# Placement of the row-maximum combine and three-part split within the Vector engine's per-unit schedule

A Trainium2 kernel in raw Bass, reviewed for correctness before it was run.

## The reference

~~~python
import numpy as np
import jax
import jax.numpy as jnp
def _softmax(x, axis=-1):
    return jax.nn.softmax(x, axis=axis)
def _gelu(x):
    return jax.nn.gelu(x, approximate=True)
def _silu(x):
    return jax.nn.silu(x)
def _sigmoid(x):
    return jax.nn.sigmoid(x)
def _layernorm(x, axis=-1, eps=1e-05):
    m = jnp.mean(x, axis=axis, keepdims=True)
    v = jnp.var(x, axis=axis, keepdims=True)
    return (x - m) / jnp.sqrt(v + eps)
def _scatter_add(tgt, idx, src, axis=0):
    return tgt.at[idx].add(src)
def _segment_sum(src, seg, n):
    return jax.ops.segment_sum(src, seg, n)
kernel_name = 'mk_xattn_seq_d2_seqx_r8_60ec42'
def setup_inputs(seed: int=0):
    np.random.seed(seed)
    _w = jnp.asarray
    def _rec_inputs():
        import jax
        import jax.numpy as jnp
        _rk = jax.random.key(seed)
        x = -0.0003929 + 0.9999 * jax.random.normal(jax.random.fold_in(_rk, 1), (8, 256, 256), jnp.float32)
        _lenS = 256 - jax.random.randint(jax.random.fold_in(_rk, 7), (8,), 0, max(1, 256 // 4) + 1, jnp.int32)
        _lenS2 = 1601 - jax.random.randint(jax.random.fold_in(_rk, 8), (8,), 0, max(1, 1601 // 4) + 1, jnp.int32)
        _ctx_2048P = jax.random.normal(jax.random.fold_in(_rk, 11), (8, 16, 256), jnp.float32)
        _ctx_2048c = jax.random.dirichlet(jax.random.fold_in(_rk, 511), 0.3 * jnp.ones((16,), jnp.float32), (8, 1601))
        _ctx_2048t = jnp.einsum('bsk,bkd->bsd', _ctx_2048c, _ctx_2048P)
        _ctx_2048t = _ctx_2048t * jax.lax.rsqrt(jnp.mean(jnp.square(_ctx_2048t)) + 1e-12) * 0.953939
        ctx_2048 = -8.57375e-05 + 0.999917 * (_ctx_2048t + 0.3 * jax.random.normal(jax.random.fold_in(_rk, 611), (8, 1601, 256), jnp.float32))
        _validS = jnp.arange(256)[None, :] < _lenS[:, None]
        _validS2 = jnp.arange(1601)[None, :] < _lenS2[:, None]
        _causal = jnp.tril(jnp.ones((256, 256), dtype=bool))
        mask_BxS2_bf1 = jnp.ones((8, 1601), dtype=bool)
        return (x, ctx_2048, mask_BxS2_bf1)
    x, ctx_2048, mask_BxS2_bf1 = _rec_inputs()
    def _L0_xattn_setup():
        import jax, jax.numpy as jnp
        import numpy as np
        HIDDEN = 256
        HEADS = 16
        HEAD_DIM = HIDDEN // HEADS
        LN_EPS = 1e-05
        GATE_INIT = 0.5
        def _layer_norm(x, gamma, beta):
            mu = jnp.mean(x, axis=-1, keepdims=True)
            var = jnp.mean(jnp.square(x - mu), axis=-1, keepdims=True)
            return (x - mu) * jax.lax.rsqrt(var + LN_EPS) * gamma + beta
        key = jax.random.key(seed)
        ks = jax.random.split(key, 8)
        B, T_TEXT, T_AUDIO = (4, 256, 1500)
        s = 0.02
        return {'hidden_states': jax.random.normal(ks[0], (B, T_TEXT, HIDDEN), jnp.float32), 'audio_kv': jax.random.normal(ks[1], (B, T_AUDIO, HIDDEN), jnp.float32), 'audio_attention_mask': jnp.ones((B, T_AUDIO), dtype=bool), 'Wq': jax.random.normal(ks[2], (HIDDEN, HIDDEN), jnp.float32) * s, 'Wk': jax.random.normal(ks[3], (HIDDEN, HIDDEN), jnp.float32) * s, 'Wv': jax.random.normal(ks[4], (HIDDEN, HIDDEN), jnp.float32) * s, 'Wo': jax.random.normal(ks[5], (HIDDEN, HIDDEN), jnp.float32) * s, 'ln_gamma': jnp.ones((HIDDEN,), jnp.float32), 'ln_beta': jnp.zeros((HIDDEN,), jnp.float32), 'gate': jnp.array([GATE_INIT], jnp.float32)}
    _L0_xattn_all = _L0_xattn_setup()
    _L0_xattn_in = {k: v for k, v in _L0_xattn_all.items() if k in ('Wq', 'Wk', 'Wv', 'Wo', 'ln_gamma', 'ln_beta', 'gate')}
    del _L0_xattn_all
    def _L1_xattn_setup():
        import jax, jax.numpy as jnp
        import numpy as np
        D = 256
        H = 16
        HD = D // H
        INNER = 4 * D
        EPS = 1e-05
        def layer_norm(x, w, b):
            mu = jnp.mean(x, axis=-1, keepdims=True)
            var = jnp.mean(jnp.square(x - mu), axis=-1, keepdims=True)
            return (x - mu) * jax.lax.rsqrt(var + EPS) * w + b
        key = jax.random.key(seed)
        ks = jax.random.split(key, 12)
        B, LQ, LK = (4, 128, 256)
        std = 0.02
        inp = {'hidden_states': jax.random.normal(ks[0], (B, LQ, D), jnp.float32), 'encoder_hidden_states': jax.random.normal(ks[1], (B, LK, D), jnp.float32), 'encoder_attention_mask': jnp.ones((B, LK), dtype=bool), 'ln1_w': jnp.ones((D,), jnp.float32), 'ln1_b': jnp.zeros((D,), jnp.float32), 'q_w': jax.random.normal(ks[2], (D, D), jnp.float32) * std, 'q_b': jnp.zeros((D,), jnp.float32), 'k_w': jax.random.normal(ks[3], (D, D), jnp.float32) * std, 'k_b': jnp.zeros((D,), jnp.float32), 'v_w': jax.random.normal(ks[4], (D, D), jnp.float32) * std, 'v_b': jnp.zeros((D,), jnp.float32), 'cproj_w': jax.random.normal(ks[5], (D, D), jnp.float32) * std, 'cproj_b': jnp.zeros((D,), jnp.float32), 'ln2_w': jnp.ones((D,), jnp.float32), 'ln2_b': jnp.zeros((D,), jnp.float32), 'fc_w': jax.random.normal(ks[6], (D, INNER), jnp.float32) * std, 'fc_b': jnp.zeros((INNER,), jnp.float32), 'proj_w': jax.random.normal(ks[7], (INNER, D), jnp.float32) * std, 'proj_b': jnp.zeros((D,), jnp.float32)}
        return inp
    _L1_xattn_all = _L1_xattn_setup()
    _L1_xattn_in = {k: v for k, v in _L1_xattn_all.items() if k in ('ln1_w', 'ln1_b', 'q_w', 'q_b', 'k_w', 'k_b', 'v_w', 'v_b', 'cproj_w', 'cproj_b', 'ln2_w', 'ln2_b', 'fc_w', 'fc_b', 'proj_w', 'proj_b')}
    del _L1_xattn_all
    return {'x': x, 'ctx_2048': ctx_2048, 'mask_BxS2_bf1': mask_BxS2_bf1, 'L0_xattn_Wq': _L0_xattn_in['Wq'], 'L0_xattn_Wk': _L0_xattn_in['Wk'], 'L0_xattn_Wv': _L0_xattn_in['Wv'], 'L0_xattn_Wo': _L0_xattn_in['Wo'], 'L0_xattn_ln_gamma': _L0_xattn_in['ln_gamma'], 'L0_xattn_ln_beta': _L0_xattn_in['ln_beta'], 'L0_xattn_gate': _L0_xattn_in['gate'], 'L1_xattn_ln1_w': _L1_xattn_in['ln1_w'], 'L1_xattn_ln1_b': _L1_xattn_in['ln1_b'], 'L1_xattn_q_w': _L1_xattn_in['q_w'], 'L1_xattn_q_b': _L1_xattn_in['q_b'], 'L1_xattn_k_w': _L1_xattn_in['k_w'], 'L1_xattn_k_b': _L1_xattn_in['k_b'], 'L1_xattn_v_w': _L1_xattn_in['v_w'], 'L1_xattn_v_b': _L1_xattn_in['v_b'], 'L1_xattn_cproj_w': _L1_xattn_in['cproj_w'], 'L1_xattn_cproj_b': _L1_xattn_in['cproj_b'], 'L1_xattn_ln2_w': _L1_xattn_in['ln2_w'], 'L1_xattn_ln2_b': _L1_xattn_in['ln2_b'], 'L1_xattn_fc_w': _L1_xattn_in['fc_w'], 'L1_xattn_fc_b': _L1_xattn_in['fc_b'], 'L1_xattn_proj_w': _L1_xattn_in['proj_w'], 'L1_xattn_proj_b': _L1_xattn_in['proj_b']}
def reference(x, ctx_2048, mask_BxS2_bf1, L0_xattn_Wq, L0_xattn_Wk, L0_xattn_Wv, L0_xattn_Wo, L0_xattn_ln_gamma, L0_xattn_ln_beta, L0_xattn_gate, L1_xattn_ln1_w, L1_xattn_ln1_b, L1_xattn_q_w, L1_xattn_q_b, L1_xattn_k_w, L1_xattn_k_b, L1_xattn_v_w, L1_xattn_v_b, L1_xattn_cproj_w, L1_xattn_cproj_b, L1_xattn_ln2_w, L1_xattn_ln2_b, L1_xattn_fc_w, L1_xattn_fc_b, L1_xattn_proj_w, L1_xattn_proj_b):
    import jax
    import jax.numpy as jnp
    def _L0_xattn_ref(hidden_states, audio_kv, audio_attention_mask, Wq, Wk, Wv, Wo, ln_gamma, ln_beta, gate):
        import jax, jax.numpy as jnp
        import numpy as np
        HIDDEN = 256
        HEADS = 16
        HEAD_DIM = HIDDEN // HEADS
        LN_EPS = 1e-05
        GATE_INIT = 0.5
        def _layer_norm(x, gamma, beta):
            mu = jnp.mean(x, axis=-1, keepdims=True)
            var = jnp.mean(jnp.square(x - mu), axis=-1, keepdims=True)
            return (x - mu) * jax.lax.rsqrt(var + LN_EPS) * gamma + beta
        B, Tt, D = hidden_states.shape
        Ta = audio_kv.shape[1]
        scale = HEAD_DIM ** (-0.5)
        a = _layer_norm(audio_kv, ln_gamma, ln_beta)
        Q = (hidden_states @ Wq.T).reshape(B, Tt, HEADS, HEAD_DIM).transpose(0, 2, 1, 3)
        K = (a @ Wk.T).reshape(B, Ta, HEADS, HEAD_DIM).transpose(0, 2, 1, 3)
        V = (a @ Wv.T).reshape(B, Ta, HEADS, HEAD_DIM).transpose(0, 2, 1, 3)
        scores = jnp.einsum('bhtd,bhsd->bhts', Q, K) * scale
        mask = audio_attention_mask[:, None, None, :]
        scores = jnp.where(mask, scores, jnp.float32(-jnp.inf))
        attn = jax.nn.softmax(scores, axis=-1)
        out = jnp.einsum('bhts,bhsd->bhtd', attn, V)
        out = out.transpose(0, 2, 1, 3).reshape(B, Tt, D)
        out = out @ Wo.T
        return hidden_states + jnp.tanh(gate) * out
    def _L1_xattn_ref(hidden_states, encoder_hidden_states, encoder_attention_mask, ln1_w, ln1_b, q_w, q_b, k_w, k_b, v_w, v_b, cproj_w, cproj_b, ln2_w, ln2_b, fc_w, fc_b, proj_w, proj_b):
        import jax, jax.numpy as jnp
        import numpy as np
        D = 256
        H = 16
        HD = D // H
        INNER = 4 * D
        EPS = 1e-05
        def layer_norm(x, w, b):
            mu = jnp.mean(x, axis=-1, keepdims=True)
            var = jnp.mean(jnp.square(x - mu), axis=-1, keepdims=True)
            return (x - mu) * jax.lax.rsqrt(var + EPS) * w + b
        B, LQ, _ = hidden_states.shape
        LK = encoder_hidden_states.shape[1]
        residual = hidden_states
        x = layer_norm(hidden_states, ln1_w, ln1_b)
        q = (x @ q_w + q_b).reshape(B, LQ, H, HD).transpose(0, 2, 1, 3)
        k = (encoder_hidden_states @ k_w + k_b).reshape(B, LK, H, HD).transpose(0, 2, 1, 3)
        v = (encoder_hidden_states @ v_w + v_b).reshape(B, LK, H, HD).transpose(0, 2, 1, 3)
        scale = 1.0 / np.sqrt(HD).astype(np.float32)
        scores = jnp.einsum('bhqd,bhkd->bhqk', q, k) * scale
        mask = encoder_attention_mask[:, None, None, :]
        mask_value = jnp.finfo(scores.dtype).min
        scores = jnp.where(mask, scores, mask_value)
        attn = jax.nn.softmax(scores, axis=-1)
        out = jnp.einsum('bhqk,bhkd->bhqd', attn, v)
        out = out.transpose(0, 2, 1, 3).reshape(B, LQ, D)
        out = out @ cproj_w + cproj_b
        hidden = out + residual
        residual = hidden
        y = layer_norm(hidden, ln2_w, ln2_b)
        y = jax.nn.gelu(y @ fc_w + fc_b, approximate=True)
        y = y @ proj_w + proj_b
        return residual + y
    x = _L0_xattn_ref(x, ctx_2048, mask_BxS2_bf1, L0_xattn_Wq, L0_xattn_Wk, L0_xattn_Wv, L0_xattn_Wo, L0_xattn_ln_gamma, L0_xattn_ln_beta, L0_xattn_gate)
    x = _L1_xattn_ref(x, ctx_2048, mask_BxS2_bf1, L1_xattn_ln1_w, L1_xattn_ln1_b, L1_xattn_q_w, L1_xattn_q_b, L1_xattn_k_w, L1_xattn_k_b, L1_xattn_v_w, L1_xattn_v_b, L1_xattn_cproj_w, L1_xattn_cproj_b, L1_xattn_ln2_w, L1_xattn_ln2_b, L1_xattn_fc_w, L1_xattn_fc_b, L1_xattn_proj_w, L1_xattn_proj_b)
    return x
_drawn_inputs = setup_inputs
def setup_inputs(seed=0):
    import zlib
    import numpy as np
    out = dict(_drawn_inputs(seed))
    spreads = {'L0_xattn_ln_gamma': (1.0, 0.6),
     'L0_xattn_ln_beta': (0.0, 0.8),
     'L1_xattn_ln1_w': (1.0, 0.6),
     'L1_xattn_ln1_b': (0.0, 0.8),
     'L1_xattn_q_b': (0.0, 0.8),
     'L1_xattn_k_b': (0.0, 0.8),
     'L1_xattn_v_b': (0.0, 0.267),
     'L1_xattn_cproj_b': (0.0, 0.1),
     'L1_xattn_ln2_w': (1.0, 0.6),
     'L1_xattn_ln2_b': (0.0, 0.8),
     'L1_xattn_fc_b': (0.0, 0.1),
     'L1_xattn_proj_b': (0.0, 0.1)}
    factors = {'L0_xattn_Wq': 8.0, 'L0_xattn_Wk': 8.0, 'L1_xattn_q_w': 8.0, 'L1_xattn_k_w': 8.0}
    for name, (base, spread) in spreads.items():
        noise = np.random.default_rng([zlib.crc32(name.encode()), seed]).standard_normal(out[name].shape)
        drawn = base * np.exp(spread * noise) if base else spread * noise
        out[name] = jnp.asarray(drawn.astype(out[name].dtype))
    for name, factor in factors.items():
        out[name] = (out[name] * factor).astype(out[name].dtype)
    return out
~~~

## The kernel before

This version passed the check below.

Parts that the change does not touch are left out, as marked.

~~~python
from contextlib import ExitStack
import concourse.bass as bass
from concourse import mybir
F32 = mybir.dt.float32
BF16 = mybir.dt.bfloat16
ALU = mybir.AluOpType
ACT = mybir.ActivationFunctionType
AX = mybir.AxisListType
P = 128
B, T, S, D, H, DH, FF = 8, 256, 1601, 256, 16, 16, 1024
NT = -(-S // P)
LAST = S - (NT - 1) * P
FULL = (NT - 1) * P
CH = D // P
TT = T // P
HG = 4
NG = H // HG
VW = DH + 1
FT = FF // P
PARTS = ((0, 0), (0, 1), (1, 0), (1, 1), (0, 2), (2, 0))
RP = len(PARTS) * DH
RA = RP + 1
RB = RA + 3
CW = 401
CS = 400
LN_EPS = 1e-5
MASKED = -3.0e38
GELU_A, GELU_B = 0.7978845608028654, 0.044715
UNITS = NG * NT
LOOPS = 6
DOUBLES = ({6, 7, 12, 15, 17, 23, 28, 33, 39, 41, 45, 51},
           {5, 7, 12, 14, 19, 23, 25, 30, 37, 40, 44, 49})
EARLY = 6
# ... lines 34 to 36 left out
MAXIMA_AT = {9: ("MX", 1), 22: ("MX", 2), 35: ("MX", 3), 48: ("MX", 4)}
# ... lines 38 to 52 left out
APPLY_AT = {0: 0, 1: 1, 4: 2, 5: 3, 7: 4, 8: 5, 11: 6}
STATS_AT = {31: 0, 32: 1, 34: 2, 36: 3, 38: 4, 40: 5, 44: 6}
CTX_LOAD_AT = (43, 15)
CTX_PARTS = 4
CTX_STEP = 2
FIRST = ([("XT",)] + [("T", k) for k in range(7)] + [("K", 0, c) for c in range(4)]
         + [("Q",), ("K", 1, 0), ("K", 1, 1), ("MX", NG), ("K", 1, 2), ("K", 1, 3)])
FIRST_VALUES_AFTER = ("Q",)
FIRST_CHUNKS = {("MX", NG): range(16), ("K", 1, 2): range(16, 19), ("K", 1, 3): range(19, 16 + EARLY)}
SETUP_FIRST, SETUP_STEPS = 6, 14
FETCH_AT = (24, 37, 41)
class Block:
# ... lines 65 to 83 left out
    def outstanding(self, piece):
# ... lines 85 to 90 left out
        return min(at - n, 2)
    def group(self, g):
        return 4 * self.n + g
    def split(self, o):
# ... lines 95 to 105 left out
ORDER = {-1: (0, 0, None, 0), 0: (0, 1, None, 0), 1: (1, 0, 0, 0), 2: (0, 2, 0, 1), 3: (1, 1, 1, 0),
# ... lines 107 to 145 left out
def build(nc, x, ctx, mask, Wq0, Wk0, Wv0, Wo0, gamma0, beta0, gate, ln1_w, ln1_b, q_w, q_b, k_w, k_b, v_w, v_b,
          o_w, o_b, ln2_w, ln2_b, fc_w, fc_b, pj_w, pj_b, out):
    scr_k = nc.dram_tensor("scr_k", [CH, 3, P, S], BF16, kind="Internal").ap()
    scr_q = nc.dram_tensor("scr_q", [3, CH, P, T], BF16, kind="Internal").ap()
    scr_mask = nc.dram_tensor("scr_mask", [B, S], BF16, kind="Internal").ap()
    scr_ones = nc.dram_tensor("scr_ones", [P, 3 * 8], BF16, kind="Internal").ap()
    scr_vb = nc.dram_tensor("scr_vb", [D], F32, kind="Internal").ap()
    scr_row = nc.dram_tensor("scr_row", [2, D], F32, kind="Internal").ap()
    es = ExitStack()
    with es:
        def sb(name, shape, dt=F32):
            return es.enter_context(nc.sbuf_tensor(name, shape, dt))
        def sem(name):
            return es.enter_context(nc.semaphore(name))
# ... lines 160 to 213 left out
        p_sc = es.enter_context(nc.psum_tensor("p_sc", [P, 2, 512], F32))
        p_mx = es.enter_context(nc.psum_tensor("p_mx", [P, 2, 2, 512], F32))
        p_acc = es.enter_context(nc.psum_tensor("p_acc", [P, 512], F32))
        p_misc = es.enter_context(nc.psum_tensor("p_misc", [P, 512], F32))
# ... lines 218 to 286 left out
        LOADED, RAW_LOADED = 16 * (7 + 5 + 2 * HG + 3), 16 * 6
# ... lines 288 to 319 left out
        def _(sp):
# ... lines 321 to 411 left out
            def maxima_move(blk, g):
                G = blk.group(g)
# ... lines 414 to 492 left out
        def _(pool):
# ... lines 494 to 550 left out
            def visit(blk):
                units = range(UNITS) if blk.attends else [-1] + [u for u in blk.at]
                if blk.n0 == 16:
                    output(blk.group(0) - 1, NG - 1)
                for u in units:
                    piece = blk.at.get(u)
# ... lines 557 to 579 left out
                    if blk.attends and u % NT == 1 and (blk.n0 > 0 or u >= NT):
                        output(blk.group(u // NT) - 1, (u // NT - 1) % NG)
                    if piece and piece[0] in ("K", "Q"):
                        split_low(blk, piece)
            walk(visit)
        @block.scalar
        def _(act):
# ... lines 587 to 630 left out
                    if k == 0 and blk.n0 >= 1:
                        act.wait_ge(weighed, UNITS * blk.n)
                    rows = tile_rows(2 * k)
                    js = slice(2 * k, min(2 * k + 2, NT))
                    nj = js.stop - js.start
                    act.activation(dst[0:rows, js, :, 0:DH],
                                   res[0:rows, 0:D * nj].rearrange("p (j h d) -> p j h d", j=nj, h=H),
                                   ACT.Copy).then_inc(misc_saved, 1)
                elif kind in ("XT", "HT"):
                    act.activation((y if kind == "XT" else x_t)[:, :, :].rearrange("p c t -> p (c t)"), res,
                                   ACT.Copy).then_inc(misc_saved, 1)
                elif kind == "FC":
                    k, b = piece[1], blk.post_b
                    zk, _ = gelu_buffers(blk, k)
                    if k and blk.attends:
                        act.wait_ge(gelu_ready, 4 * b + k)
                    for a in range(2):
                        f = 2 * k + a
                        ins = act.activation(zk[:, a, :], res[:, T * a:T * a + T], ACT.Identity,
                                             bias=fcbias[:, f:f + 1])
                    ins.then_inc(misc_saved, 1)
            def square(blk, k):
                zk, tk = gelu_buffers(blk, k)
                act.wait_ge(misc_saved, blk.misc(("FC", k)) + 1)
                act.activation(tk, zk, ACT.Square).then_inc(square_ready, 1)
            def tanh(blk, k):
                _, tk = gelu_buffers(blk, k)
                act.wait_ge(cube_ready, 4 * blk.post_b + k + 1)
                act.activation(tk, tk, ACT.Tanh, scale=GELU_A * GELU_B).then_inc(tanh_ready, 1)
            def exps(blk, u):
                j, rows = u % NT, tile_rows(u % NT)
                for half in range(2):
                    k = 104 * blk.n + 2 * u + half
                    act.wait_ge(scores_ready, k + 1)
                    if half == 0 and (blk.n0 > 0 or u >= 2):
                        act.wait_ge(weighed, UNITS * blk.n + u - 1)
                    act.activation(prob[0:rows, u % 2, 2 * half:2 * half + 2, :].rearrange("p h t -> p (h t)"),
                                   p_sc[0:rows, half, :], ACT.Exp).then_inc(exp_done, 1)
            def save_sums(G, through):
                act.wait_ge(weighed, through)
                if G:
                    act.wait_ge(den_step, 2 * G - 1)
                act.activation(o_raw[:, :], p_acc[:, 0:T], ACT.Copy).then_inc(acc_saved, 1)
            def visit(blk):
                units = range(UNITS) if blk.attends else list(blk.at)
                if blk.n0 == 16:
                    save_sums(blk.group(0) - 1, UNITS * blk.n)
                for u in units:
                    if blk.attends:
                        exps(blk, u)
                    if blk.attends and u % NT == 0 and (blk.n0 > 0 or u):
                        g = u // NT
                        save_sums(blk.group(g) - 1, UNITS * blk.n + u)
                    piece = blk.at.get(u)
                    if blk.attends:
                        for k in gelu_steps(blk, u, 2):
                            tanh(blk, k)
                        for k in gelu_steps(blk, u, 0):
                            square(blk, k)
                    if piece and piece[0] not in ("MX", "WO", "PJ"):
                        save_piece(blk, piece)
                    if blk.n0 < 0 and piece == FIRST_VALUES_AFTER:
                        for k in range(NT // 2 + 1):
                            act.wait_ge(first_values, k + 1)
                            js = tile_pair(k)
                            rows = tile_rows(js[0])
                            act.activation(vals[0][0:rows, js[0]:js[-1] + 1, :, 0:DH],
                                           p_mx[0:rows, k // 2 % 2, k % 2, 0:D * len(js)].rearrange(
                                               "p (j h d) -> p j h d", j=len(js), h=H),
                                           ACT.Copy).then_inc(first_values_saved, 1)
                    if not blk.attends and piece:
                        for k in gelu_steps(blk, u, 0):
                            square(blk, k)
                        for k in gelu_steps(blk, u, 2):
                            tanh(blk, k)
                    if blk.n0 < 0 and piece == ("K", 1, 1):
                        act.wait_ge(loaded, LOADED)
                        act.activation(tgate, tgate, ACT.Tanh).then_inc(gate_ready, 1)
            walk(visit)
        @block.vector
        def _(dve):
            dve.memset(p_acc[:, :], 0.0).then_inc(dve_step, 1)
            dve.wait_ge(raw_loaded, RAW_LOADED)
            dve.wait_ge(const_made, 5)
            dve.tensor_copy(raw_o.rearrange("p c g q d -> p (c g q) d")[:, :, 0:DH],
                            raw_wo.rearrange("p c (h d) -> p (c h) d", d=DH)).then_inc(w_padded, 1)
            dve.wait_ge(mask_in, 16)
            for src, dst in ((mask_u[:, 0:FULL].rearrange("b (p j) -> b j p", j=NT - 1),
                              mask_h[:, 0:FULL].rearrange("b (j p) -> b j p", j=NT - 1)),
                             (mask_u[:, FULL:S], mask_h[:, FULL:S])):
                ins = dve.tensor_scalar(dst, src, -1.0, -MASKED, ALU.add, ALU.mult)
            ins.then_inc(mask_made, 1)
            scale = float(DH) ** -0.5
            def fold_first():
                dve.wait_ge(bias_summed, 1)
                dve.tensor_copy(kbias[0], p_misc[:, 0:2]).then_inc(bias_saved, 1)
                dve.memset(qbias[0], 0.0).then_inc(bias_saved, 1)
                dve.tensor_copy(cols[:, 39:41], p_misc[:, 2:4]).then_inc(bias_saved, 1)
                dve.wait_ge(w_saved, 3)
                for c in range(CH):
                    for w in (wk[0], wv[0]):
                        dve.tensor_scalar(w[:, c, :], w[:, c, :], c_g0[:, c:c + 1], None, ALU.mult
                                          ).then_inc(folded, 1)
                    dve.tensor_scalar(wq[0][:, c, :], wq[0][:, c, :], scale, None, ALU.mult).then_inc(folded, 1)
            def read_shifts():
                dve.wait_ge(loaded, LOADED)
                dve.wait_ge(bias_summed, 2)
                dve.tensor_tensor(qbias[1], p_acc[:, T:T + 2], qbias[1], ALU.add).then_inc(bias_saved, 1)
                dve.tensor_tensor(fcbias, p_acc[:, T + 2:T + 10], fcbias, ALU.add).then_inc(bias_saved, 1)
                dve.wait_ge(bias_saved, 5)
                dve.tensor_scalar(qbias[1], qbias[1], scale, None, ALU.mult).then_inc(folded, 1)
                dve.wait_ge(row_summed, 1)
                dve.tensor_copy(bias_row[:, 0, :], p_sc[0:1, 0, 0:D]).then_inc(row_saved, 1)
                dve.tensor_tensor(bias_row[:, 1, :], p_sc[0:1, 1, 0:D], hid[0:1, 0, :], ALU.add
                                  ).then_inc(row_saved, 1)
            def fold_second():
                for c in range(CH):
                    dve.tensor_scalar(wq[1][:, c, :], wq[1][:, c, :], c_w1[:, c:c + 1], scale, ALU.mult, ALU.mult
                                      ).then_inc(folded, 1)
                    dve.tensor_scalar(wfc[:, c, :], wfc[:, c, :], c_w2[:, c:c + 1], None, ALU.mult
                                      ).then_inc(folded, 1)
            def reduce_chunk(blk, g, c):
                k = 16 * blk.group(g) + c
                dve.wait_ge(chunk_ready, k + 1)
                dve.tensor_reduce(maxes[:, c:c + 1], p_mx[:, c % 2, :, 0:CW], AX.XY, ALU.max).then_inc(chunk_done, 1)
                if c == 15:
                    split_maxima(blk.group(g))
            def split_maxima(G):
                dve.wait_ge(chunk_done, 16 * (G + 1))
                dve.tensor_reduce(neg_max[:, :], maxes[:, :].rearrange("p (a b) -> p a b", b=2), AX.X, ALU.max,
                                  negate=True).then_inc(max_step, 1)
                dve.wait_ge(max_step, 4 * G + 1)
                dve.tensor_copy(max_parts[:, 0, :], neg_max[:, :]).then_inc(max_step, 1)
                dve.wait_ge(max_step, 4 * G + 2)
                dve.tensor_tensor(neg_max[:, :], neg_max[:, :], max_parts[:, 0, :], ALU.subtract).then_inc(max_step, 1)
                dve.wait_ge(max_step, 4 * G + 3)
                dve.tensor_copy(max_parts[:, 1, :], neg_max[:, :]).then_inc(max_step, 1)
                dve.wait_ge(max_step, 4 * G + 4)
                dve.tensor_tensor(max_parts[:, 2, :], neg_max[:, :], max_parts[:, 1, :], ALU.subtract
                                  ).then_inc(max_split, 1)
            def divide(G, g, step):
                if step == 0:
                    dve.wait_ge(acc_saved, G + 1)
                    if G:
                        dve.wait_ge(o_scaled, G)
                    dve.transpose(o_tr[:, :], o_raw[:, :]).then_inc(den_step, 1)
                elif step == 1:
                    dve.wait_ge(den_step, 2 * G + 1)
                    dve.reciprocal(o_rec[:, :], o_tr[:, :].rearrange("p (c d) -> p c d", d=32)[:, :, DH]
                                   ).then_inc(den_step, 1)
                elif g % 2:
                    dve.wait_ge(o_scaled, G + 1)
                    dve.transpose(o_t[:, g // 2, :], o_pair[:, :]).then_inc(o_ready, 1)
            def ctx_stat_tiles(blk, js, ahead):
                if js[0] == 0:
                    dve.wait_ge(ctx_in, 16 * (CTX_PARTS + 1) * (blk.n + 1 + ahead))
                    if blk.n0 < 0:
                        dve.wait_ge(const_made, 1)
                for j in js:
                    ins = dve.bn_stats(st[:, j, :], ctxn[:, j, :])
                if js[-1] == NT - 1:
                    ins.then_inc(ctx_stats, 1)
            def ctx_var_all(b):
                hold(dve, ctx_stats, b + 1)
                for j in range(NT):
                    ins = dve.bn_aggr(mv[:, j, :], st[:, j, :])
                ins.then_inc(ctx_var, 1)
            def ln_rows(k, src, b):
                for t in range(TT):
                    ins = dve.bn_stats(st2[:, t, :], src[:, t, :])
                ins.then_inc(ln_stats[k], 1)
                hold(dve, ln_stats[k], b + 1)
                for t in range(TT):
                    ins = dve.bn_aggr(mv2[:, t, :], st2[:, t, :])
                ins.then_inc(ln_var[k], 1)
            def ln_apply(k, src, b):
                dve.wait_ge(ln_rstd[k], b + 1)
                for t in range(TT):
                    ins = dve.tensor_scalar(normed[:, t, :], src[:, t, :], mv2[:, t, 0:1], rstd2[:, t:t + 1],
                                            ALU.subtract, ALU.mult)
                ins.then_inc(ln_done[k], 1)
            def do_piece(blk, piece):
                kind, m, res = piece[0], blk.misc(piece), bank(blk, piece)
                if kind == "MX":
                    dve.wait_ge(misc_ready, m + 1)
                    if blk.n0 >= 0:
                        dve.wait_ge(max_in, 48 * blk.group(piece[1]))
                    dve.tensor_copy(max_rows[:, :], res[0:24, 0:P // 2].bitcast(BF16)).then_inc(misc_saved, 1)
                elif kind in ("K", "Q"):
                    o = split_no(piece)
                    s, (ps, left) = blk.split(o), split_space(blk, o)
                    bias = kbias[blk.prep][:, piece[1]:piece[1] + 1] if kind == "K" else None
                    w = chunk_cols(piece[2]) if kind == "K" else 512
                    dve.wait_ge(high_ready, s + 1)
                    if blk.split_ever(o):
                        dve.wait_ge(low_ready, s - 1)
                    if kind == "K":
                        dve.scalar_tensor_tensor(out=left[:, 0:w], in0=res[:, 0:w], scalar=bias,
                                                 in1=ps[:, 0, 0:w], op0=ALU.add, op1=ALU.subtract
                                                 ).then_inc(misc_saved, 1)
                    else:
                        for c in range(CH):
                            cs = slice(T * c, T * c + T)
                            ins = dve.scalar_tensor_tensor(out=left[:, cs], in0=res[:, cs],
                                                           scalar=qbias[blk.prep][:, c:c + 1],
                                                           in1=ps[:, 0, cs], op0=ALU.add, op1=ALU.subtract)
                        ins.then_inc(misc_saved, 1)
                    dve.wait_ge(misc_saved, m + 1)
                    dve.tensor_copy(ps[:, 1, 0:w], left[:, 0:w]).then_inc(mid_ready, 1)
                elif kind == "WO":
                    t, b = piece[1], blk.post_b
                    dve.wait_ge(misc_ready, m + 1)
                    if blk.post == 0:
                        if t == 0 and blk.n0 != 1:
                            dve.wait_ge(kept, b)
                        if blk.n0 == 1:
                            dve.wait_ge(gate_ready, 1)
                        dve.scalar_tensor_tensor(out=x1[:, t, :], in0=res[:, 0:D], scalar=tgate,
                                                 in1=xin[1 - blk.par][:, t, :], op0=ALU.mult, op1=ALU.add
                                                 ).then_inc(misc_saved, 1)
                    else:
                        if t == 0:
                            dve.wait_ge(kept, b + 1)
                        dve.tensor_tensor(hid[:, t, :], res[:, 0:D], kept_at(blk, None)[:, t, :], ALU.add
                                          ).then_inc(misc_saved, 1)
                        if t == 1:
                            dve.wait_ge(misc_saved, m + 1)
                            ln_rows(1, hid, b)
                elif kind == "PJ":
                    t, b = piece[1], blk.post_b
                    dve.wait_ge(misc_ready, m + 1)
                    if t == 0:
                        dve.wait_ge(hid_biased, b + 1)
                        if blk.n0 == 16:
                            dve.wait_ge(y_out, 16 * b)
                    dve.scalar_tensor_tensor(out=y[:, t, :], in0=res[:, 0:D], scalar=0.5, in1=hid[:, t, :],
                                             op0=ALU.mult, op1=ALU.add).then_inc(misc_saved, 1)
            def visit(blk):
                if not blk.attends and blk.prep == 0:
                    ctx_stat_tiles(blk, range(NT), 1)
                    ctx_var_all(blk.prep_b)
                    fold_first()
                    ctx_apply(dve, blk, range(NT))
                if blk.n0 == 16:
                    for step in range(3):
                        divide(blk.group(0) - 1, NG - 1, step)
                for u in (range(UNITS) if blk.attends else list(blk.at)):
                    piece = blk.at.get(u)
                    cs = unit_chunks(blk, u)
                    if blk.attends and piece and piece[0] == "MX":
                        do_piece(blk, piece)
                    for g, c in cs:
                        reduce_chunk(blk, g, c)
                    divides = blk.attends and (blk.n0 > 0 or u >= NT)
                    if divides and u % NT in (1, 3):
                        divide(blk.group(u // NT) - 1, (u // NT - 1) % NG, (u % NT + 1) // 2)
                    if blk.n0 == 0:
                        if u <= 6:
                            ctx_stat_tiles(blk, tile_pair(u), 1)
                        if u == 6:
                            ctx_var_all(blk.prep_b)
                    if blk.n0 in (1, 3) and u in STATS_AT:
                        ctx_stat_tiles(blk, tile_pair(STATS_AT[u]), 2)
                    if blk.n0 in (1, 3) and u == max(STATS_AT) + 1:
                        ctx_var_all(next_prep_b(blk))
                    if blk.post == 1 and (u == 8 if blk.attends else piece == ("HT",)):
                        ln_apply(1, hid, blk.post_b)
                    if blk.prep == 1 and u == 10:
                        if blk.post == 1:
                            dve.wait_ge(ln_done[1], blk.post_b + 1)
                        else:
                            dve.wait_ge(misc_saved, blk.misc(("WO", 1)) + 1)
                        ln_rows(0, x1, blk.prep_b)
                    if blk.prep == 1 and u == 13:
                        if blk.post == 1:
                            dve.wait_ge(misc_saved, blk.misc(("HT",)) + 1)
                        ln_apply(0, x1, blk.prep_b)
                    if not blk.attends:
                        for k in gelu_steps(blk, u, 1):
                            zk, tk = gelu_buffers(blk, k)
                            dve.wait_ge(square_ready, 4 * blk.post_b + k + 1)
                            dve.scalar_tensor_tensor(out=tk, in0=tk, scalar=1.0 / GELU_B, in1=zk,
                                                     op0=ALU.add, op1=ALU.mult).then_inc(cube_ready, 1)
                        for k in gelu_steps(blk, u, 3):
                            zk, tk = gelu_buffers(blk, k)
                            dve.wait_ge(tanh_ready, 4 * blk.post_b + k + 1)
                            dve.scalar_tensor_tensor(out=g_t[:, 2 * k:2 * k + 2, :], in0=tk, scalar=1.0, in1=zk,
                                                     op0=ALU.add, op1=ALU.mult).then_inc(gelu_ready, 1)
                    if piece and piece[0] in ("K", "Q", "WO", "PJ") or blk.n0 < 0 and piece[0] == "MX":
                        do_piece(blk, piece)
                        if blk.n0 < 0 and piece[0] == "MX":
                            read_shifts()
                    if blk.n0 == 0 and u == 8:
                        fold_second()
                    if divides and u % NT == 0:
                        divide(blk.group(u // NT) - 1, (u // NT - 1) % NG, 0)
            walk(visit)
        @block.tensor
        def _(pe):
            mm = nc.tensor.matmul
            pe.wait_ge(const_made, 4)
            pe.wait_ge(dve_step, 1)
            pe.wait_ge(raw_loaded, RAW_LOADED)
            for k, dst in ((1, p_sc[:, 0, :]), (2, p_sc[:, 1, :]), (0, p_mx[:, 0, 0, :])):
                for ci in range(CH):
                    for co in range(CH):
                        ins = nc.tensor.transpose(dst[:, D * ci + P * co:D * ci + P * co + P],
                                                  raw_qkv[k][:, co, P * ci:P * ci + P], ident[:, :])
                ins.then_inc(w_turned, 1)
            pe.wait_ge(w_padded, 1)
            for k, dst in enumerate((p_mx[:, 0, 1, :], p_mx[:, 1, 0, :])):
                for g in range(2):
                    for ce in range(CH):
                        ins = nc.tensor.transpose(
                            dst[:, D * g + P * ce:D * g + P * ce + P],
                            raw_o[:, ce, 2 * k + g, :, :].rearrange("p q d -> p (q d)"), ident[:, :])
                ins.then_inc(w_turned, 1)
            def shifts(into, jobs):
                for w, shift, col, nm in jobs:
                    for m in range(nm):
                        for c in range(CH):
                            ins = mm(into[:, col + m:col + m + 1], w[:, c, P * m:P * m + P], shift[:, c:c + 1],
                                     start=(c == 0), stop=(c == CH - 1))
                ins.then_inc(bias_summed, 1)
            pe.wait_ge(w_saved, 2)
            shifts(p_misc, [(wk[0], c_b0, 0, CH), (wv[0], c_b0, 2, CH)])
            pe.wait_ge(bias_saved, 3)
            pe.wait_ge(folded, 3 * CH)
            def second_setup(step):
                if step == 0:
                    pe.wait_ge(misc_saved, make_block(-1, 0).misc(("MX", NG)))
                    pe.wait_ge(loaded, LOADED)
                if step < CH + FT:
                    w, shift, col, m = (wq[1], c_b1, 0, step) if step < CH else (wfc, c_b2, CH, step - CH)
                    for c in range(CH):
                        ins = mm(p_acc[:, T + col + m:T + col + m + 1], w[:, c, P * m:P * m + P], shift[:, c:c + 1],
                                 start=(c == 0), stop=(c == CH - 1))
                    if step == CH + FT - 1:
                        ins.then_inc(bias_summed, 1)
                    return
                if step == CH + FT:
                    pe.wait_ge(vb_moved, 16 * 5)
                    pe.wait_ge(w_saved, 5)
                l, k = (step - CH - FT) // 2, step % 2
                for g in (2 * k, 2 * k + 1):
                    ins = mm(p_sc[0:1, l, 0:D], vb_pad[l][:, g:g + 1], wo[l][:, g, :],
                             start=(g == 0), stop=(g == NG - 1))
                if step == SETUP_STEPS - 1:
                    ins.then_inc(row_summed, 1)
            def first_value_tiles(blk, k):
                if k == 0:
                    pe.wait_ge(w_saved, 5)
                if k >= 4:
                    pe.wait_ge(first_values_saved, k - 3)
                for j in tile_pair(k):
                    r, o = tile_rows(j), D * (j % 2)
                    for c in range(CH):
                        ins = mm(p_mx[0:r, k // 2 % 2, k % 2, o:o + D], ctxt[:, j, c, 0:r], wv[blk.prep][:, c, :],
                                 start=(c == 0), stop=(c == CH - 1))
                ins.then_inc(first_values, 1)
            def mm4(into, weights, moving, start, stop):
                rows = weights.shape[-1]
                for r0 in range(0, rows, P // 4):
                    r1 = min(r0 + P // 4, rows)
                    ins = mm(into[r0:r1, :], weights[:, r0:r1], moving, start=start, stop=stop)
                return ins
            def scores(blk, u, half):
                g, j = u // NT, u % NT
                rows = tile_rows(j)
                k = 104 * blk.n + 2 * u + half
                if blk.n0 > 0 or u:
                    pe.wait_ge(exp_done, k - 1)
                elif half == 0:
                    pe.wait_ge(misc_saved, blk.misc0)
                    pe.wait_ge(row_saved, 2)
                    pe.wait_ge(const_made, 13)
                if half == 0 and j == 0:
                    pe.wait_ge(max_in, 48 * (blk.group(g) + 1))
                for q in range(2):
                    h = HG * g + 2 * half + q
                    ins = mm4(p_sc[0:rows, half, T * q:T * q + T], kst[0:RB, h, P * j:P * j + rows],
                              qst[0:RB, h, :], start=True, stop=True)
                ins.then_inc(scores_ready, 1)
            def chunk(blk, g, c):
                k = 16 * blk.group(g) + c
                if blk.n0 >= 0 or g > NG or c >= 2:
                    pe.wait_ge(chunk_done, k - 1)
                elif c == 0:
                    pe.wait_ge(ones_in, 32)
                    pe.wait_ge(first_values_saved, NT // 2 + 1)
                at, gg = (blk.n + 1, g - NG) if g >= NG else (blk.n, g)
                if c == 0:
                    pe.wait_ge(k_in[gg], 112 * (at + 1))
                    pe.wait_ge(q_in[gg], 96 * (at + 1))
                h, t, half = HG * gg + c // 4, c // 2 % 2, c % 2
                for w in range(2):
                    s0 = 2 * CS * half + CS * w
                    ins = mm4(p_mx[:, c % 2, w, 0:CW], qst[0:RA, h, P * t:P * t + P], kst[0:RA, h, s0:s0 + CW],
                              start=True, stop=True)
                ins.then_inc(chunk_ready, 1)
            def weigh(par, units_before, G, u, first):
                g, j = u // NT, u % NT
                rows = tile_rows(j)
                pe.wait_ge(exp_done, 2 * units_before + 2)
                if j == 0 and not first:
                    pe.wait_ge(acc_saved, G)
                for q in range(HG):
                    h = HG * g + q
                    ins = mm(p_acc[32 * q:32 * q + VW, 0:T],
                             vals[par][0:rows, j, h, :], prob[0:rows, u % 2, q, :],
                             start=(j == 0), stop=(j == NT - 1))
                ins.then_inc(weighed, 1)
            def do_piece(blk, piece):
                kind, m, res = piece[0], blk.misc(piece), bank(blk, piece)
                before = m - blk.outstanding(piece)
                if blk.n0 >= 0 or before:
                    pe.wait_ge(misc_saved, before)
                if kind == "T":
                    k = piece[1]
                    js = range(2 * k, min(2 * k + 2, NT))
                    if blk.prep == 0:
                        pe.wait_ge(ctx_normed, NT * blk.prep_b + js[-1] + 1)
# ... lines 1053 to 1095 left out
                elif kind == "WO":
                    t = piece[1]
                    pe.wait_ge(o_ready, blk.group(0) // 2)
                    pe.wait_ge(rows_placed, 128)
                    mm4(res[:, 0:D], ones_row[0:1, :], bias_row[0:1, blk.post, :], start=True, stop=False)
# ... lines 1101 to 1115 left out
                elif kind == "MX":
                    pe.wait_ge(max_split, blk.group(piece[1]) + 1)
                    ins = nc.tensor.transpose(res[0:24, 0:P // 2].bitcast(BF16),
                                              max_parts[:, :, :].rearrange("p k a -> p (k a)"), ident_h[:, :])
# ... lines 1120 to 1122 left out
            def visit(blk):
                for u in (range(UNITS) if blk.attends else list(blk.at)):
                    piece = blk.at.get(u)
                    cs = unit_chunks(blk, u)
                    if blk.attends:
                        scores(blk, u, 0)
                        if piece and piece[0] == "MX":
                            do_piece(blk, piece)
                        if cs:
                            chunk(blk, *cs[0])
                        scores(blk, u, 1)
                        if len(cs) > 1:
                            chunk(blk, *cs[1])
                        if piece and piece[0] != "MX":
                            do_piece(blk, piece)
# ... lines 1138 to 1140 left out
                        else:
                            weigh(blk.par, UNITS * blk.n + u - 1, blk.group((u - 1) // NT), u - 1,
                                  blk.n0 == 0 and u == 1)
                    elif blk.n0 == 16 and u == list(blk.at)[0]:
                        weigh_last_of_before(blk)
                    if not blk.attends:
                        if blk.n0 < 0 and piece == ("MX", NG):
                            for step in range(SETUP_FIRST):
                                second_setup(step)
                        for g, c in cs:
                            chunk(blk, g, c)
                            if g == NG and 1 <= c <= SETUP_STEPS - SETUP_FIRST:
# ... lines 1153 to 1160 left out
_INS = ['x', 'ctx_2048', 'mask_BxS2_bf1', 'L0_xattn_Wq', 'L0_xattn_Wk', 'L0_xattn_Wv', 'L0_xattn_Wo',
# ... lines 1162 to 1165 left out
def kernel(**inputs):
# ... lines 1167 to 1172 left out
    for name in _INS:
# ... lines 1174 to 1177 left out
        args.append(nc.dram_tensor(f"in_{name}_dram", a.shape, _mybir.dt.from_np(a.dtype), kind="ExternalInput").ap())
    args.append(nc.dram_tensor("out_0_dram", (B, T, D), F32, kind="ExternalOutput").ap())
# ... lines 1180 to 1183 left out
~~~

## The change

The last step of each head group's maxima combines 16 chunk maxima into negated row maxima and splits them into three bf16 parts, using a chain of five short Vector instructions with waits between them. The change takes this chain out of `reduce_chunk` and issues it at the end of the unit whose chunks include number 15. The unit's LayerNorm steps and PSUM evacuations then go first, so the misc bank is released sooner. The arithmetic, the semaphores and their counts stay as they were.

~~~diff
--- before.py
+++ after.py
@@ -752,10 +752,8 @@
             def reduce_chunk(blk, g, c):
                 k = 16 * blk.group(g) + c
                 dve.wait_ge(chunk_ready, k + 1)
                 dve.tensor_reduce(maxes[:, c:c + 1], p_mx[:, c % 2, :, 0:CW], AX.XY, ALU.max).then_inc(chunk_done, 1)
-                if c == 15:
-                    split_maxima(blk.group(g))
             def split_maxima(G):
                 dve.wait_ge(chunk_done, 16 * (G + 1))
                 dve.tensor_reduce(neg_max[:, :], maxes[:, :].rearrange("p (a b) -> p a b", b=2), AX.X, ALU.max,
                                   negate=True).then_inc(max_step, 1)
@@ -923,8 +921,11 @@
                     if blk.n0 == 0 and u == 8:
                         fold_second()
                     if divides and u % NT == 0:
                         divide(blk.group(u // NT) - 1, (u // NT - 1) % NG, 0)
+                    for g, c in cs:
+                        if c == 15:
+                            split_maxima(blk.group(g))
             walk(visit)
         @block.tensor
         def _(pe):
             mm = nc.tensor.matmul
~~~

## The check

The check is the build for the chip, then a run in the instruction-level simulator with its race detector on. The run must end, and the outputs must be finite and agree with the reference within bounds. The ways it can end:

A. it passes
B. a data race: two accesses to the same memory (SBUF, PSUM or DRAM) that nothing orders, a PSUM bank conflict among them
C. a semaphore race: a wait that different increments can meet, or an increment or clear that is not ordered with a wait and can change what the wait sees
D. deadlock or hang: instructions wait on each other for ever, whether the build finds the cycle, the simulator stops, or the run times out
E. NaN or inf turns up in an output or on the way
F. wrong values: finite, but they differ from the reference by more than the check allows
G. a read of memory that was never written or still holds another tile's data, or an access out of bounds
H. the build refuses the kernel: no space, an operand or instruction that the hardware rules do not allow, or a check of the builder such as low-precision accumulation
I. the chip stops the program with an error

## The review, before the run

**What moves.** `split_maxima(G)` is the only code shown that increments `max_split`, and it runs in the Vector queue. It used to follow the reduction of chunk 15 directly. It now follows everything else in the unit, including `do_piece(blk, piece)`. The question is whether anything the Vector engine waits for between the two places needs `max_split`.

**Attending blocks.**
- PE runs an "MX" piece after `scores(blk, u, 0)` and before the unit's chunks. Vector runs it before its reductions.
- So the split an MX piece needs must come from an earlier unit, and moving it within that unit is harmless.
- The other Vector waits there include `high_ready`, `low_ready`, `misc_ready` for WO or PJ, `acc_saved`, `o_scaled` and the LayerNorm semaphores. In the code shown, none of these depends on that unit's split.

**Opening block (`blk.n0 < 0`): the place deserving the least trust.**
- `FIRST_CHUNKS = {("MX", NG): range(16), ...}` puts chunks 0 to 15 in the same unit as the piece `("MX", NG)`. PE's loop confirms it with `if g == NG and 1 <= c <= SETUP_STEPS - SETUP_FIRST`, which spreads eight setup steps over these chunks.
- `group(g)` is `4 * self.n + g`, so with n = -1 the group is G = 0. This is the first split of the run.

Vector's order in this unit is now:
1. `reduce_chunk` for c = 0..15, bringing `chunk_done` to 16.
2. `blk.n0 < 0 and piece[0] == "MX"` holds, so `do_piece` starts with `dve.wait_ge(misc_ready, m + 1)`.
3. `read_shifts()`.
4. The new loop, where c == 15 calls `split_maxima(0)` and its last instruction increments `max_split` to 1.

PE's order is six setup steps, the 16 chunks with eight more setup steps, then its MX piece. That piece waits with `pe.wait_ge(max_split, blk.group(piece[1]) + 1)`, which is `max_split >= 1`. Only after it does PE transpose `max_parts` into the misc bank and let `misc_ready` reach m + 1.

Vector therefore waits at step 2 for PE's transpose, while PE waits for step 4. `max_split` is 0 and no earlier split exists to satisfy it. `misc_ready` counts pieces in PE order, so a later piece cannot supply the missing count either. The two engines hold each other for ever. ScalarE then stalls at the next K piece, and attention never begins.

In the old order, step 4 came between steps 1 and 2, which is why the previous version finished.

**Could another failure come first?**
- Everything before this point is unchanged: weight turning, bias folding, context tiles, the K and Q pieces, and the 16 chunks.
- The 16 chunks on PE do not need the split. From chunk 2 on, each waits `chunk_done >= k - 1`, and Vector still reduces them all.
- `second_setup(0)` waits for earlier pieces to be saved and for `loaded`. Its later steps wait for `vb_moved` and `w_saved`, neither of which is touched.

**Other checks.**
- `maxes` reuse: this unit stops at c = 15, so no chunk of the next group overwrites `maxes[:, 0]` before the combine. In attending blocks, a unit holding chunk 15 and the next group's chunk 0 would now overwrite it. The unit assignment is not fully visible, and the run does not get that far.
- `max_step` thresholds 4G+1 to 4G+4 still match four increments per call.
- `split_maxima` is called once per group, as before, so totals are unchanged.
- Shapes, dtypes, PSUM banks and allocations are unchanged, so a build refusal or uninitialised read has no new source.
- Numerics are unchanged.

Chances: A 3%, B 1%, C 1%, D 93%, E 0%, F 1%, G 1%, H 0%, I 0%.

Forecast: D.

## The result

The version deadlocked.

~~~text
DeadlockException: Deadlock detected!
simulate(): machine quiescent with 20 timeline(s) still parked — deadlock:
  core 0 I-13729: parked on DeviceAcquire { device: Engine { engine: PE, component: WAIT_STAGE }, role: OTHER, parts: DeviceParts { mask: 65535, mode: 0 } }
  core 0 I-13729: parked on SemWait { wait: SyncWait { sync_type: semaphore, id: 131, ant_name: Some("max_split"), wait_mode: sem_ge_imm, wait_value: Some(1), wait_reg: None }, receive_overhead_ns: 29 }
  core 0 I-13732: parked on DeviceAcquire { device: Engine { engine: PE, component: WAIT_STAGE }, role: OTHER, parts: DeviceParts { mask: 65535, mode: 0 } }
  core 0 I-148: parked on SemWait { wait: SyncWait { sync_type: semaphore, id: 136, ant_name: Some("misc_saved"), wait_mode: sem_ge_imm, wait_value: Some(16), wait_reg: None }, receive_overhead_ns: 0 }
  core 0 I-2342: parked on SemWait { wait: SyncWait { sync_type: semaphore, id: 138, ant_name: Some("mid_ready"), wait_mode: sem_ge_imm, wait_value: Some(8), wait_reg: None }, receive_overhead_ns: 35 }
  core 0 I-2344: parked on DeviceAcquire { device: Engine { engine: Pool, component: WAIT_STAGE }, role: OTHER, parts: DeviceParts { mask: 65535, mode: 0 } }
  core 0 I-2346: parked on DeviceAcquire { device: Engine { engine: Pool, component: WAIT_STAGE }, role: OTHER, parts: DeviceParts { mask: 65535, mode: 0 } }
  core 0 I-2348: parked on DeviceAcquire { device: Engine { engine: Pool, component: WAIT_STAGE }, role: OTHER, parts: DeviceParts { mask: 65535, mode: 0 } }
  core 0 I-2350: parked on DeviceAcquire { device: Engine { engine: Pool, component: WAIT_STAGE }, role: OTHER, parts: DeviceParts { mask: 65535, mode: 0 } }
  core 0 I-2351: parked on DeviceAcquire { device: Engine { engine: Pool, component: WAIT_STAGE }, role: OTHER, parts: DeviceParts { mask: 65535, mode: 0 } }
  core 0 I-2352: parked on DeviceAcquire { device: Engine { engine: Pool, component: WAIT_STAGE }, role: OTHER, parts: DeviceParts { mask: 65535, mode: 0 } }
  core 0 I-2353: parked on DeviceAcquire { device: Engine { engine: Pool, component: WAIT_STAGE }, role: OTHER, parts: DeviceParts { mask: 65535, mode: 0 } }
  core 0 I-2354: parked on DeviceAcquire { device: Engine { engine: Pool, component: WAIT_STAGE }, role: OTHER, parts: DeviceParts { mask: 65535, mode: 0 } }
  core 0 I-2358: parked on DeviceAcquire { device: Engine { engine: Pool, component: ISSUE_QUEUE }, role: OTHER, parts: DeviceParts { mask: 65535, mode: 0 } }
  core 0 I-3286: parked on SemWait { wait: SyncWait { sync_type: sema
~~~

## The repair

A later version passed the same check. Against the failing version:

~~~diff
--- before.py
+++ after.py
@@ -871,20 +871,23 @@
                     ctx_apply(dve, blk, range(NT))
                 if blk.n0 == 16:
                     for step in range(3):
                         divide(blk.group(0) - 1, NG - 1, step)
                 for u in (range(UNITS) if blk.attends else list(blk.at)):
                     piece = blk.at.get(u)
                     cs = unit_chunks(blk, u)
                     if blk.attends and piece and piece[0] == "MX":
                         do_piece(blk, piece)
+                    late_split = bool(blk.attends and cs and cs[-1][1] == 15)
                     for g, c in cs:
                         reduce_chunk(blk, g, c)
+                        if c == 15 and not late_split:
+                            split_maxima(blk.group(g))
                     divides = blk.attends and (blk.n0 > 0 or u >= NT)
                     if divides and u % NT in (1, 3):
                         divide(blk.group(u // NT) - 1, (u // NT - 1) % NG, (u % NT + 1) // 2)
                     if blk.n0 == 0:
                         if u <= 6:
                             ctx_stat_tiles(blk, tile_pair(u), 1)
                         if u == 6:
                             ctx_var_all(blk.prep_b)
                     if blk.n0 in (1, 3) and u in STATS_AT:
@@ -912,25 +915,24 @@
                         for k in gelu_steps(blk, u, 3):
                             zk, tk = gelu_buffers(blk, k)
                             dve.wait_ge(tanh_ready, 4 * blk.post_b + k + 1)
                             dve.scalar_tensor_tensor(out=g_t[:, 2 * k:2 * k + 2, :], in0=tk, scalar=1.0, in1=zk,
                                                      op0=ALU.add, op1=ALU.mult).then_inc(gelu_ready, 1)
                     if piece and piece[0] in ("K", "Q", "WO", "PJ") or blk.n0 < 0 and piece[0] == "MX":
                         do_piece(blk, piece)
                         if blk.n0 < 0 and piece[0] == "MX":
                             read_shifts()
+                    if late_split:
+                        split_maxima(blk.group(cs[-1][0]))
                     if blk.n0 == 0 and u == 8:
                         fold_second()
                     if divides and u % NT == 0:
                         divide(blk.group(u // NT) - 1, (u // NT - 1) % NG, 0)
-                    for g, c in cs:
-                        if c == 15:
-                            split_maxima(blk.group(g))
             walk(visit)
         @block.tensor
         def _(pe):
             mm = nc.tensor.matmul
             pe.wait_ge(const_made, 4)
             pe.wait_ge(dve_step, 1)
             pe.wait_ge(raw_loaded, RAW_LOADED)
             for k, dst in ((1, p_sc[:, 0, :]), (2, p_sc[:, 1, :]), (0, p_mx[:, 0, 0, :])):
                 for ci in range(CH):
~~~

## Which parts matter

Each of these was run through the same check:

- only the part of the repair at lines 880 to 882 (from `for g, c in cs:`) of the failing version: failed with a data race ("RaceCondition: Single-core race (core 0) / READ(neg_max) without proper synchronization with prior op WRITE(neg_max) which is DVE instruction #95, but this READ is only synchronized with DVE instructions through #91. / Prior Instruction I-8933 : DVE TensorReduce wait:S[chunk_done]>=16 out=[dt.float32@neg_max_set:[[8, 128], [1, 8]]] in=[dt.float32@maxes_set:[[16, 128], [2, 8], [1, 2]]] op=AluOpType.max axis=AxisListType.X negate=True  update:S[max_step]++1")
- only the part of the repair at lines 925 to 927 (from `for g, c in cs:`) of the failing version: deadlocked, as before
- the repair without its part at lines 921 to 921 (from `if blk.n0 == 0 and u == 8:`) of the failing version: deadlocked, as before
- the repair without its part at lines 925 to 927 (from `for g, c in cs:`) of the failing version: failed with a data race ("RaceCondition: Single-core race (core 0) / READ(neg_max) without proper synchronization with prior op WRITE(neg_max) which is DVE instruction #95, but this READ is only synchronized with DVE instructions through #91. / Prior Instruction I-8933 : DVE TensorReduce wait:S[chunk_done]>=16 out=[dt.float32@neg_max_set:[[8, 128], [1, 8]]] in=[dt.float32@maxes_set:[[16, 128], [2, 8], [1, 2]]] op=AluOpType.max axis=AxisListType.X negate=True  update:S[max_step]++1")

## Why

**The fault.** The change took `if c == 15:` / `split_maxima(blk.group(g))` out of `reduce_chunk` and issued the call in a loop at the very end of the unit. In the opening block that puts it behind a wait which needs its result.

The unit is the one for the piece `("MX", NG)`. `FIRST_CHUNKS` gives it `range(16)`, so it holds chunk 15, and the Vector engine also evacuates the piece itself there.

**Vector order in that unit**
1. It reduces the 16 chunks.
2. It calls `do_piece`, which starts with `dve.wait_ge(misc_ready, m + 1)`.
3. It calls `read_shifts()`.
4. It calls `split_maxima`, whose last instruction is the only printed increment of `max_split`.

**PE order in that unit.** The chunks come first, as the passing version needed. Then the piece waits with `pe.wait_ge(max_split, blk.group(piece[1]) + 1)`. With n = -1, `group(NG)` is 4 × (-1) + 4 = 0, so the wait is for 1. Only after the transpose can `misc_ready` rise.

Vector therefore holds at step 2 for PE, and PE holds for Vector's step 4.

**The tool's message.** It shows PE I-13729 on `max_split`, value 1. Two more parked waits fit if the opening block follows `FIRST`:
- Fifteen pieces precede this one (one XT, seven T, four K, one Q, two K). A wait for `misc_saved` 16 is then a wait for this piece to be saved.
- Seven K or Q pieces precede it, so `mid_ready` 8 belongs to `("K", 1, 2)`, which is later in Vector's queue.

No printed entry names the Vector engine or `misc_ready`, and the message is cut off, so the `misc_ready` wait is read from the code.

**What the repair does.** All three of its parts are needed together. Leaving out 880 to 882 alone was not run, but they define `late_split`, which the part at 921 reads.
- **Lines 880 to 882** compute `late_split` and restore the early call where it is false. It is always false in a block that does not attend, so the opening split again precedes the `misc_ready` wait. This breaks the cycle.
- **Lines 925 to 927** remove the trailing loop. With 880 to 882 alone, group 0 is split twice. By the second call `max_step` is already 4, so its waits for 1 to 4 order nothing, and the copy can read `neg_max` before the new `TensorReduce` has written it. That is the reported race, with `chunk_done` 16 marking group 0.
- **Line 921** issues the late call in attending units. Without it the kernel deadlocks: where `late_split` is true, neither the early call nor any other runs.

The race also shows that Vector got past the old holding point. If waits are not counted as instructions, #91 is the `fcbias` add covered by `dve.wait_ge(bias_saved, 5)`. The three remaining instructions of `read_shifts()` are #92 to #94, and the second call's reduce is #95.

Removing the loop alone deadlocks because no call of `split_maxima` is left.

**Cure or silence.** This is a cure: the producer stands before the wait that depends on it, and no wait was weakened.

**Not settled**
- In the run without line 921, the parked wait is not printed. By the code it should be a later `max_split` value than 1.
- The repair places the late call before `fold_second()` and the last `divide`. Whether that position matters depends on the unit assignment, which is not fully visible.
- The `cs[-1][1] == 15` test would also protect `maxes` if chunk 0 of the next group followed in the same unit. No run shows whether such a unit exists.
- Returning every split to `reduce_chunk` is simply the version before the change, which passed.

## On a chip

It would hang on a chip too, because each engine's wait precedes, in its own program order, the instruction the other needs. This rests on the code; the Trainium skill's page "Debugging Trainium Hangs" lists an unsatisfiable set of semaphore waits as a cause of kernel hangs and describes the execution timeout that follows.

## The review in hindsight

The forecast was right in letter and in cause. The deciding step was to treat the opening block apart from the attending blocks: `FIRST_CHUNKS` puts chunks 0 to 15 in the same unit as `("MX", NG)`, and the condition `blk.n0 < 0 and piece[0] == "MX"` runs `do_piece` before the new trailing loop. Computing `group(NG)` as 0 gave the exact wait, `max_split >= 1`, that the tool printed.

The judgement on attending blocks has support: the repaired version keeps a late call there and passes, though before the last `divide`, so the very end of the unit was not tried without the opening-block fault. It rested on PE running the MX piece before the unit's chunks, so the split must come from an earlier unit.

One small flaw: for attending blocks the review says that moving the split "within that unit is harmless", and later allows that a unit holding chunk 15 and the next group's chunk 0 would overwrite `maxes`. The first statement covered only the waits. The repair's test on `cs[-1][1]` handles that second hazard, though no run shows that it occurs.

## What to carry to other kernels

When a step that increments a semaphore moves later in an engine's queue, list every wait it now stands behind and follow each one to the engine that satisfies it. If that engine waits for the moved increment first, the two hold each other for ever. Check start-up blocks separately, because they may place producer and consumer in one trip where the steady loop keeps them in different trips. Where a helper's waits are absolute counts, such as `4 * G + 1`, call it exactly once per index: a second call finds the counts already met, and its waits order nothing.
